# A change to a kernel

A Trainium2 kernel in raw Bass. Each change is traced through the code before it is run; then its result is given, and at the end why.

## The inputs

The reference program's inputs, by name, type and shape:

~~~text
x: float32 [16, 128, 256]
ctx_1024: float32 [16, 128, 256]
mask_1x1xSxS2_ik0: int32 [1, 1, 128, 128]
mask_BxS2_bk0: bool [16, 128]
L0_xattn_wq_w: float32 [256, 256]
L0_xattn_wq_b: float32 [256]
L0_xattn_wk_w: float32 [256, 256]
L0_xattn_wk_b: float32 [256]
L0_xattn_wv_w: float32 [256, 256]
L0_xattn_wv_b: float32 [256]
L0_xattn_out_w: float32 [256, 256]
L0_xattn_out_b: float32 [256]
L0_ffn_w_gate: float32 [8, 256]
L0_ffn_w1: float32 [8, 256, 128]
L0_ffn_w2: float32 [8, 128, 256]
L0_ffn_w3: float32 [8, 256, 128]
L0_ffn_sw1: float32 [256, 256]
L0_ffn_sw2: float32 [256, 256]
L0_ffn_sw3: float32 [256, 256]
L0_ffn_expert_bias: float32 [8]
L1_ffn_router_kernel_DE: float32 [256, 8]
L1_ffn_kernel_gating_EDF: float32 [8, 256, 512]
L1_ffn_kernel_up_EDF: float32 [8, 256, 512]
L1_ffn_kernel_down_EFD: float32 [8, 512, 256]
L2_xattn_Wq: float32 [256, 256]
L2_xattn_bq: float32 [256]
L2_xattn_Wk: float32 [256, 256]
L2_xattn_bk: float32 [256]
L2_xattn_Wv: float32 [256, 256]
L2_xattn_bv: float32 [256]
L2_xattn_Wo: float32 [256, 256]
L2_xattn_bo: float32 [256]
L2_ffn_kernel: float32 [256, 256]
L2_ffn_bias: float32 [256]
L2_ffn_a: float32 [256, 16]
L2_ffn_b: float32 [16, 256]
L3_xattn_Wk1: float32 [256, 256]
L3_xattn_Wq1: float32 [256, 256]
L3_xattn_Wv1: float32 [256, 256]
L3_xattn_Wk2: float32 [256, 256]
L3_xattn_Wq2: float32 [256, 256]
L3_xattn_Wv2: float32 [256, 256]
L3_xattn_W1: float32 [256, 256]
L3_xattn_b1: float32 [256]
L3_xattn_W2: float32 [256, 256]
L3_xattn_b2: float32 [256]
L3_xattn_gamma: float32 [256]
L3_xattn_beta: float32 [256]
L3_ffn_gate_w: float32 [8, 256]
L3_ffn_w1: float32 [8, 1024, 256]
L3_ffn_w2: float32 [8, 256, 1024]
L3_ffn_w3: float32 [8, 1024, 256]
~~~

## The kernel

This version passes the check below. Parts that the changes do not touch are left out, as marked.

~~~python
from contextlib import ExitStack
import concourse.bass as bass
from concourse import mybir
P = 128
TILES = 16
T = 4
GROUPS = TILES // T
STREAMS = 2
TS = T // STREAMS
FIRST = TILES - T
D = 256
KC = D // P
H = 16
HD = D // H
E = 8
# ... lines 16 to 24 left out
VW = 2 * HD
HIDS = {1: 512, 3: 1024}
PAIRBLK = [4 * (b + 1) for b in range(4)]
PRW = sum(4 * n * HD for n in PAIRBLK)
# ... lines 29 to 37 left out
ds = bass.ds
# ... lines 39 to 45 left out
class BankPlan:
# ... lines 47 to 50 left out
    def phase(self, keys, turns, ring=None):
        if ring is not None:
# ... lines 53 to 68 left out
        plan = {key: (b, base, per[b], k) for key, (b, base, k) in table.items()}
# ... lines 70 to 72 left out
def job(plan, key, turn):
    b, base, per, k = plan[key]
    return b, turn * per + (base + k + 1)
class Waits:
    def __init__(self, engine):
        self.engine = engine
        self.plan = None
    def at_least(self, sem, plan, key, turn, more):
        b, n = job(plan, key, turn)
        _, base, _, k = plan[key]
        if self.plan is not plan:
            self.plan, self.had = plan, {}
        if self.had.get(b, -1) < base + k + more:
# ... lines 86 to 93 stand in the diff
    pre = bp.phase([("wab", 0), ("wab", 1), ("bo",)], 1)
    k1 = [("cT", 0), ("cT", 1), ("kT", 0), ("kT", 1)] + [("v", t) for t in range(T)]
    k1 += [("xT0", 0), ("xT0", 1), ("qT", 0), ("qT", 1)]
    UNITS = 2 * T
    att_order = []
    for n in range(UNITS + 4):
        att_order += [(a, n - lag) for a, lag in (("s", 0), ("p", 2), ("v", 3)) if 0 <= n - lag < UNITS]
        if n >= 5 and n % 2 == 1:
            att_order.append(("o", (n - 5) // 2))
    for a, i in att_order:
        if a in ("s", "p"):
            k1 += [(a, i, 0), (a, i, 1)]
        elif a == "o":
            k1.append(("o", i))
        elif i % 2 == 0:
            k1.append(("acc", "oT", i // 2))
    k1 += [("aT", 0), ("aT", 1)] + [("xo", t) for t in range(T)] + [("xT1", 0), ("xT1", 1), ("lg",)]
    ffn_steps = []
    for i in range(T + 3):
        if i < T:
            ffn_steps.append(("up", i))
        if 2 <= i < T + 2:
            ffn_steps.append(("hT", i - 2))
        if i >= 3:
            ffn_steps.append(("down", i - 3))
# ... lines 119 to 127 stand in the diff
    jr1 = bp.phase([("dn",)], 1)
    j2 = bp.phase(l1_keys, 1)
    def moe_steps(h, kind):
        ups = [(0, c) for c in range(h)] + [(1, c) for c in range(h)]
        downs = [(1, c) for c in range(h)] + [(0, c) for c in range(h)]
        steps = []
        for n in range(2 * h):
            if kind != "end":
                if n == h - 1:
                    steps.append(("xsT", 1))
                if n == 2 * h - 1:
                    steps.append(("xsT", 0))
            if kind != "end" or ups[n][0] == 0:
                steps.append(("up",) + ups[n])
            if kind != "start" or downs[n][0] == 0:
                steps.append(("down",) + downs[n])
        return steps
    def moe_keys(steps):
        keys = []
        for s in steps:
            if s[0] == "down":
                if s[2] == 0:
                    keys.append(("acc", "y", s[1]))
            else:
                keys.append(s)
# ... lines 153 to 172 left out
    at = k3.index(("xT7", 0))
    j3 = bp.phase(k3[:at] + front3 + k3[at:] + [("lg1",), ("rk",)], GROUPS - 1)
    j3e = bp.phase(k3 + [("lg1",), ("rk",)], 1)
    moe[3] = moe_plan(HIDS[3])
    ctx = ExitStack()
    with ctx:
        def sb(name, shape, dt=F32):
            return ctx.enter_context(nc.sbuf_tensor(name, shape, dt))
        sems = {}
        def sem(name):
            if name not in sems:
                sems[name] = ctx.enter_context(nc.semaphore(name))
            return sems[name]
        bank = [ctx.enter_context(nc.psum_tensor(f"bank{b}", [P, 512], F32)) for b in range(8)]
        bank_full = [sem(f"bank_full{b}") for b in range(8)]
        bank_empty = [sem(f"bank_empty{b}") for b in range(8)]
# ... lines 189 to 201 left out
        causal16 = sb("causal16", [P, H, H])
# ... lines 203 to 207 left out
        keymask8 = sb("keymask8", [P, TILES * P // 4], I32)
        Wr0 = sb("w_router0", [P, KC, E])
        Wr = {1: sb("w_router1", [P, KC, E]), 3: sb("w_router3", [P, KC, E])}
        IDX = sb("slot_index", [P, TILES * 2], U32)
        IDXG = sb("slot_index_group", [P, T * 2], U32)
        IDXP = sb("slot_index_gather", [P, 2, T * 2], U32)
        CW = sb("combine_weight", [P, TILES * 2])
        CWP = sb("combine_weight_group", [P, T * 2])
        WREG = sb("weights", [P, 9984])
        BIG = sb("work", [P, 12288])
        KB, SB = 3, 4
        kEO = BIG[:, 0:2048].rearrange("p (c a n) -> p c a n", c=KC, a=2)
# ... lines 220 to 227 stand in the diff
        CG2 = sb("ctx_rows_layer1", [P, T, D])
        NA = sb("norm_rows_layer1", [P, T, D])
        PRDA = sb("products_dve", [P, 4 * H * HD])
        PAR = sb("head_parity", [P, 2])
        CKM = sb("k_bias_by_parity", [P, KC, 2])
        LGA = sb("router0_logits", [P, TILES * E])
        cT = sb("ctx_cols", [P, KC, T * P])
        kT = sb("k_cols", [P, KC, T * P])
        qT = sb("q_cols", [P, KC, T * P])
        XN = sb("norm_rows", [P, T, D])
        xT = sb("norm_cols", [P, KC, T * P])
        AO = sb("att_rows", [P, T, D])
        aT = sb("att_cols", [P, KC, T * P])
        OT = BIG[:, 11776:12288]
        V0 = sb("v_rows", [P, T, H, VW])
        SPAN = sb("span", [P, H, P])
# ... lines 244 to 252 left out
        MX16 = sb("row_max16", [P, T * H])
        RC16 = sb("row_rec16", [P, T * H])
# ... lines 255 to 267 left out
        jrow_i = BIG[0:1, 4096:4096 + MOE_TILES * E].bitcast(I32)
# ... lines 269 to 282 left out
        LORA_A = BIG[0:16, 3072:3072 + D]
        LORA_B = BIG[0:16, 3072 + D:3072 + 2 * D]
        WB = [BIG[:, 6144 * u:6144 * (u + 1)] for u in range(2)]
        SG0 = BIG[:, 7168:8704].rearrange("p (b n) -> p b n", b=len(RING))
        HB0 = BIG[:, 8704:9472].rearrange("p (b n) -> p b n", b=3)
        HT0 = BIG[:, 9472:10240].rearrange("p (b n) -> p b n", b=3)
        S16 = EXTRA[:, 0:1024].rearrange("p (t h k) -> p t h k", t=T, h=H)
        S16b = EXTRA[:, 1024:2048].rearrange("p (t h k) -> p t h k", t=T, h=H)
        O16 = EXTRA[:, 2048:3072].rearrange("p (t n) -> p t n", t=T)
        DIAG = 2 * E * E + E
        XE = BIG[:, 0:KC * E * DIAG].rearrange("p (c n) -> p c n", c=KC)
        OHS = BIG[:, 2176:2688].rearrange("p (a n) -> p a n", a=2 * T)
        OWS = BIG[:, 2688:3200].rearrange("p (t n) -> p t n", t=T)
        OWT = BIG[:, 3200:3712].rearrange("p (t n) -> p t n", t=T)
        GT = BIG[:, 3712:4224]
        SGR = BIG[:, 4224:5248].rearrange("p (t k n) -> p t k n", t=T, k=2)
        HR = BIG[:, 5248:6272].rearrange("p (a n) -> p a n", a=2 * T)
        HS = BIG[:, 6272:6336]
        EO = BIG[:, 6336:6592]
# ... lines 302 to 307 left out
        SC2 = BIG[:, 0:512].rearrange("p (t k) -> p t k", t=T)
        PT2 = BIG[:, 512:1024].rearrange("p (t k) -> p t k", t=T)
        V2 = BIG[:, 1024:2048].rearrange("p (t n) -> p t n", t=T)
        V4 = BIG[:, 2048:3072].rearrange("p (t n) -> p t n", t=T)
        V3 = BIG[:, 3072:4096].rearrange("p (t n) -> p t n", t=T)
        k4T = BIG[:, 4096:5120].rearrange("p (c n) -> p c n", c=KC)
        IN3 = BIG[:, 5120:6144].rearrange("p (t n) -> p t n", t=T)
        N1 = BIG[:, 6144:7168].rearrange("p (t n) -> p t n", t=T)
        N2 = BIG[:, 7168:8192].rearrange("p (t n) -> p t n", t=T)
        R3 = BIG[:, 8192:9216].rearrange("p (t n) -> p t n", t=T)
        hT3 = BIG[:, 9216:10240].rearrange("p (c n) -> p c n", c=KC)
        hTt = BIG[:, 10240:11264].rearrange("p (c n) -> p c n", c=KC)
        N2B = BIG[:, 11264:12288].rearrange("p (t n) -> p t n", t=T)
        YA = [buf[:, 0:2 * T * D].rearrange("p (a n) -> p a n", n=D) for buf in (EXTRA, BIG)]
# ... lines 322 to 327 left out
        def per_tile(ps, n=D):
            return ps[:, 0:TS * n].rearrange("p (t n) -> p t n", t=TS)
        xstream = lambda g, u: X[:, ds((T * g + TS * u) * D, TS * D)]
# ... lines 331 to 337 left out
        R0 = lambda i, n=E: BIG[:, 10240 + TILES * E * i:10240 + TILES * E * i + TILES * n].rearrange("p (t e) -> p t e", t=TILES)
        R0CMP = [BIG[:, 1024 * i:1024 * (i + 1)] for i in range(2)]
        xg = lambda g, t: X[:, ds((T * g + t) * D, D)]
        xgroup = lambda g: X[:, ds(g * T * D, T * D)].rearrange("p (t n) -> p t n", t=T)
        def bc(ap, n):
            return ap.unsqueeze(len(ap.shape)).to_broadcast(list(ap.shape) + [n])
        def rep(ap, n, at=1):
            s = list(ap.shape)
            return ap.unsqueeze(at).to_broadcast(s[:at] + [n] + s[at:])
        consts = [(maski, mask_qk), (keymask8[:, :].bitcast(U8), mask_bk.partition_broadcast(P)),
                  (ebias[:, :], ins["ebias"].partition_broadcast(P)),
                  (Wr0[:, :, :], ins["wr0"]), (Wr[1][:, :, :], ins["wr1"]), (Wr[3][:, :, :], ins["wr3"]),
# ... lines 350 to 358 left out
        def score_products(tt, dst, t, k):
            nk = PAIRBLK[k]
            q = NQ[:, t, :].rearrange("p (h d) -> p h d", h=H)
            kv = CG2[:, t, :].rearrange("p (k d) -> p k d", k=H)
            return tt(dst.rearrange("p (h k d) -> p h k d", h=4, d=HD), rep(q[:, 4 * k:4 * k + 4, :], nk, 2), rep(kv[:, 0:nk, :], 4), ALU.mult)
        def value_products(tt, dst, t, k):
            nk = PAIRBLK[k]
            vt = CG2[:, t, :].rearrange("p (k d) -> p d k", k=H)
            return tt(dst.rearrange("p (h d k) -> p h d k", h=4, d=HD), rep(S16b[:, t, 4 * k:4 * k + 4, 0:nk], HD, 2), rep(vt[:, :, 0:nk], 4), ALU.mult)
        block = ctx.enter_context(nc.Block())
        @block.sync
        def _(sp):
            def load_x(g, name):
                sp.dma_start(xgroup(g), x_in[ds(g * T, T), :, :].rearrange("t p n -> p t n")).then_inc(sem(name), 16)
# ... lines 373 to 378 left out
            sp.dma_start(CG2[:, :, :], ctx_in[0:T, :, :].rearrange("t p n -> p t n")).then_inc(sem("ctx2_loaded"), 16)
# ... lines 380 to 386 left out
            def ctx_loads():
                b, n = job(j1, ("cT", 1), 0)
                sp.wait_ge(bank_full[b], n + 1)
                sp.dma_start(CG[:, :, :], ctx_in[T:2 * T, :, :].rearrange("t p n -> p t n")).then_inc(sem("ctx_loaded"), 16)
                with sp.Fori(1, GROUPS - 1) as g:
                    b, n = job(jf, ("cT", 1), g)
                    sp.wait_ge(bank_full[b], n)
                    sp.dma_start(CG[:, :, :], ctx_in[ds((g + 1) * T, T), :, :].rearrange("t p n -> p t n")).then_inc(sem("ctx_loaded"), 16)
                    sp.wait_ge(sem("normed_l1"), 2 * g)
                    sp.dma_start(CG2[:, :, :], ctx_in[ds(g * T, T), :, :].rearrange("t p n -> p t n")).then_inc(sem("ctx2_loaded"), 16)
# ... lines 397 to 399 left out
                sp.wait_ge(sem("normed_l1"), 2 * last)
                sp.dma_start(CG2[:, :, :], ctx_in[last * T:GROUPS * T, :, :].rearrange("t p n -> p t n")).then_inc(sem("ctx2_loaded"), 16)
# ... lines 402 to 405 left out
            def experts(layer):
# ... lines 407 to 410 left out
                def load_up(u, j):
                    e = sp.value_load(tile_e[0:1, ds(j, 1)], min_val=0, max_val=E - 1)
                    sp.dma_start(WB[u][:, 0:split], wsrc[ds(e, 1), :, 0:split].rearrange("a p n -> p (a n)")).then_inc(sem(f"up_loaded{u}"), 16)
                def load_down(u, j):
                    e = sp.value_load(tile_e[0:1, ds(j, 1)], min_val=0, max_val=E - 1)
                    sp.dma_start(WB[u][:, split:width], wsrc[ds(e, 1), :, split:width].rearrange("a p n -> p (a n)")).then_inc(sem(f"down_loaded{u}"), 16)
                def load_rows(u, j):
                    r = sp.value_load(tile_r[0:1, ds(j, 1)], min_val=0, max_val=SPARE)
                    sp.dma_start(XS[:, u, :], xs_dram[ds(r * SLOT, SLOT), :]).then_inc(sem(f"rows_loaded{u}"), 16)
                def filled(plan, turn, key):
                    b, n = job(plan, key, turn)
                    sp.wait_ge(bank_full[b], n + 1)
                    sp.sem_inc(sem("sp_passed"), 1)
                def store(plan, turn, u, j, i):
# ... lines 425 to 427 left out
                    b, n = job(plan, ("acc", "y", u), turn)
                    sp.wait_ge(bank_empty[b], n + 1)
                    sp.sem_inc(sem("sp_passed"), 1)
                    r = sp.value_load(tile_r[0:1, ds(j, 1)], min_val=0, max_val=SPARE)
                    sp.dma_start(ys_dram[ds(r * SLOT, SLOT), :], YS[:, u, :]).then_inc(sem(f"y_stored{u}"), 16)
                first, start, loop, end = (moe[layer][kind][1] for kind in ("first", "start", "loop", "end"))
                def pair(plan, turn, i, before, more):
# ... lines 435 to 437 left out
                    filled(plan, turn, ("up", 0, h - 1))
# ... lines 439 to 443 left out
                    if more:
                        filled(plan, turn, ("xsT", 0))
                        load_rows(0, 2 * i + 4)
                        filled(plan, turn, ("up", 1, h - 1))
# ... lines 448 to 475 left out
            b, n = job(j3f, ("cT", 1), 0)
            sp.wait_ge(bank_full[b], n + 1)
            sp.dma_start(CG[:, :, :], ctx_in[T:2 * T, :, :].rearrange("t p n -> p t n")).then_inc(sem("ctx_loaded"), 16)
            with sp.Fori(0, GROUPS - 2) as i:
                b, n = job(j3, ("cT", 1), i)
                sp.wait_ge(bank_full[b], n + 1)
                sp.dma_start(CG[:, :, :], ctx_in[ds((i + 2) * T, T), :, :].rearrange("t p n -> p t n")).then_inc(sem("ctx_loaded"), 16)
# ... lines 483 to 488 left out
            with sp.Fori(0, GROUPS) as g:
                sp.wait_ge(sem("x_final"), PRIMED + g + 1)
                sp.dma_start(out[ds(g * T, T), :, :].rearrange("t p n -> p t n"), xgroup(g)).then_inc(sem("out_stored"), 16)
            sp.wait_ge(sem("out_stored"), 16 * GROUPS)
        @block.tensor
        def _(pe):
# ... lines 495 to 528 left out
            def logits(plan, g, name, w, src=xT):
                ps, b = fill(plan, g, (name,))
                for t in range(T):
                    for c in range(KC):
                        last = mm(ps[:, t * E:(t + 1) * E], src[:, c, t * P:(t + 1) * P], w[:, c, :], c == 0, c == KC - 1)
                last.then_inc(bank_full[b], 1)
            def list_ranks(plan, g, turn):
                ps, b = fill(plan, g, ("rk",))
                pe.wait_ge(sem("selected"), turn + 1)
                for t in range(T):
                    for s in range(t + 1):
                        mm(ps[:, t * E:(t + 1) * E], tri[:, :] if s == t else ones[:, :], SEL[:, s, :], s == 0, s == t)
                for s in range(T):
                    last = mm(ps[:, T * E:(T + 1) * E], ones[:, :], SEL[:, s, :], s == 0, s == T - 1)
                last.then_inc(bank_full[b], 1)
            def layer1_logits(plan, turn, g):
                pe.wait_ge(sem("normed_l1"), 2 * g + 2)
# ... lines 546 to 548 left out
                logits(plan, turn, "lg1", Wr[1], kT)
            def phase1(plan, turn, g, prev):
# ... lines 551 to 599 left out
                            last = mm(ps_o[32 * c:32 * c + 32, blk * P:(blk + 1) * P], V0[:, t, 4 * blk + c, :], PT[:, u, h, :])
                        if j == 1:
                            last.then_inc(bank_full[b_o], 1)
                for t in range(T):
                    ready(plan, turn, ("o", t))
                turn_rows(plan, turn, "aT", AO)
                ready(plan, turn, ("aT", 0))
                ready(plan, turn, ("aT", 1))
                rows1(plan, turn, "xo", W0["o"], aT)
                if prev is not None:
                    layer1_logits(plan, turn, prev)
                pe.wait_ge(sem("normed"), 2 * g + 2)
# ... lines 612 to 622 stand in the diff
                        last.then_inc(bank_full[b], 1)
                    elif s == "hT":
                        ready(plan, turn, ("up", i))
                        ps, b = fill(plan, turn, ("hT", i))
                        for a in range(2):
                            last = pe.transpose(ps[:, a * P:(a + 1) * P], HB0[:, i % 3, a * P:(a + 1) * P], ident[:, :])
                        last.then_inc(bank_full[b], 1)
                    else:
                        ps, b = fill(plan, turn, ("acc", "y", t))
                        ready(plan, turn, ("hT", i))
                        for a in range(2):
# ... lines 634 to 641 stand in the diff
                mm(ps[:, 0:E], ones[:, :], SEL[:, 0, :]).then_inc(bank_full[b], 1)
                pe.wait_ge(sem("first_rows_spread"), 2)
                ps, b = fill(jr0, 0, ("gt",))
                for e in range(E):
                    for c in range(KC):
                        last = mm(ps[:, 0:256], XE[:, c, P * e:P * e + P], W13[:, c, 256 * e:256 * e + 256],
                                  e == 0 and c == 0, e == E - 1 and c == KC - 1)
                last.then_inc(bank_full[b], 1)
                ready(jr0, 0, ("gt",))
            def routed(g):
                pe.wait_ge(sem("pairs_built"), g + 1)
                ps, b = fill(jr, g, ("ow",))
# ... lines 654 to 672 left out
            def experts(layer, i, kind, turn, before, before_turn):
# ... lines 674 to 676 left out
                up = {u: WB[u][:, 0:KC * 2 * hc * P].rearrange("p (c n) -> p c n", c=KC) for u in range(2)}
                dn = {u: WB[u][:, KC * 2 * hc * P:KC * 2 * hc * P + hc * D].rearrange("p (c n) -> p c n", c=hc) for u in range(2)}
                def emptied_before(key):
                    b, n = job(before, key, before_turn)
                    pe.wait_ge(bank_empty[b], n + 1)
                ybank = {}
                for s in steps:
# ... lines 684 to 687 left out
                    elif s[0] == "up":
# ... lines 689 to 695 left out
                        for a in range(2):
                            for j in range(2):
                                c = 2 * s[2] + j
                                for k in range(KC):
                                    last = mm(ps[:, (2 * a + j) * P:(2 * a + j + 1) * P], up[u][:, k, (a * hc + c) * P:(a * hc + c + 1) * P],
                                              xsT[:, u, k, :], k == 0, k == KC - 1)
                        last.then_inc(bank_full[b], 1)
                    else:
# ... lines 704 to 706 left out
                        if u == 0:
                            ready(plan, turn, ("up", 0, s[2]))
                        else:
                            emptied_before(("up", 1, s[2]))
# ... lines 711 to 721 left out
            def phase3(plan, turn, g, following, front_only=False):
# ... lines 723 to 825 left out
                if following is not None:
# ... lines 827 to 829 left out
                logits(plan, turn, "lg1", Wr[3])
                list_ranks(plan, turn, g + GROUPS)
                if following is not None:
# ... lines 833 to 845 left out
            phase1(j1, 0, 0, None)
            with pe.Fori(0, GROUPS - 1) as n:
                phase1(jf, n, n + 1, n)
            routed_start()
            with pe.Fori(0, GROUPS) as g:
                routed(g)
            routed_end()
            layer1_logits(j2, 0, GROUPS - 1)
            list_ranks(j2, 0, GROUPS - 1)
# ... lines 855 to 864 left out
            phase3(j3f, 0, 0, None, True)
            with pe.Fori(0, GROUPS - 1) as g:
                phase3(j3, g, g, g + 1)
            phase3(j3e, 0, GROUPS - 1, None)
            all_experts(3)
        @block.scalar
        def _(act):
            fulls = Waits(act)
            def full(plan, g, key):
                b = fulls.at_least(bank_full, plan, key, g, 1)
                return bank[b], b
            def copy_cols(plan, g, name, dst, bias=None):
                for m in range(KC):
                    ps, b = full(plan, g, (name, m))
                    if bias is None:
                        act.activation(dst[:, m, :], ps[:, :], ACT.Copy).then_inc(bank_empty[b], 1)
                    else:
                        act.activation(dst[:, m, :], ps[:, :], ACT.Identity, bias=col_bias[:, bias, m:m + 1]).then_inc(bank_empty[b], 1)
            def phase1(plan, turn, g, prev):
# ... lines 884 to 889 left out
                for t in range(T):
                    ps, b = full(plan, turn, ("v", t))
                    act.activation(V0[:, t, :, 0:HD], ps[:, 0:D].rearrange("p (h d) -> p h d", h=H), ACT.Copy).then_inc(bank_empty[b], 1)
                copy_cols(plan, turn, "xT0", xT)
                copy_cols(plan, turn, "qT", qT, CQ0)
                for n in range(UNITS + 4):
                    if n >= 5 and n % 2 == 1:
                        ps, b = full(plan, turn, ("acc", "oT", (n - 5) // 2))
                        act.activation(OT[:, :], ps[:, :], ACT.Copy).then_inc(bank_empty[b], 1)
# ... lines 899 to 902 left out
                            ps, b = full(plan, turn, ("s", n, x))
                            for h in range(4 * x, 4 * x + 4):
                                last = act.activation(SC[:, u, h, :], ps[:, (h % 4) * P:(h % 4 + 1) * P], ACT.Exp, bias=MX[:, 32 + 8 * u + h:33 + 8 * u + h])
                            last.then_inc(bank_empty[b], 1)
                    if 2 <= n < UNITS + 2:
                        i = n - 2
                        for x in range(2):
                            ps, b = full(plan, turn, ("p", i, x))
                            act.activation(PT[:, i % KB, 4 * x:4 * x + 4, :], ps[:, :].rearrange("p (h k) -> p h k", h=4), ACT.Copy).then_inc(bank_empty[b], 1)
                    if n == L1_SHIFT and prev is not None:
                        exps16(prev)
                copy_cols(plan, turn, "aT", aT)
# ... lines 915 to 922 stand in the diff
                        ps, b = full(plan, turn, ("up", i))
                        for a in range(2):
                            last = act.activation(SG0[:, b, a * P:(a + 1) * P], ps[:, a * 256:a * 256 + P], ACT.Silu)
                        last.then_inc(sem("silu_rows"), 1)
# ... lines 927 to 934 stand in the diff
            def routed(g):
                ps, b = full(jr, g, ("ow",))
                act.activation(OWT, ps[:, :].rearrange("p (t n) -> p t n", t=T), ACT.Copy).then_inc(bank_empty[b], 1)
                for t in range(T):
                    ps, b = full(jr, g, ("gu", t))
                    act.activation(SGR[:, t, :, :], ps[:, :].rearrange("p (k n) -> p k n", k=2)[:, :, 0:HID0], ACT.Silu).then_inc(sem("routed_silu"), 1)
            def exps16(g):
                act.wait_ge(sem("shifted16"), g + 1)
                act.activation(EXTRA[:, 1024:2048], EXTRA[:, 1024:2048], ACT.Exp).then_inc(sem("probs16"), 1)
            def router_exps(turn):
                act.wait_ge(sem("router_in"), 2 * turn + 1)
                act.activation(small[:, 1, :], small[:, 1, :], ACT.Exp).then_inc(sem("router_exp"), 1)
                act.wait_ge(sem("router_in"), 2 * turn + 2)
                act.activation(small[:, 8, 0:T], small[:, 8, 0:T], ACT.Exp).then_inc(sem("router_exp"), 1)
            def experts(layer, i, kind, turn):
                steps, plan = moe[layer][kind]
                h = HIDS[layer] // P // 2
                for s in steps:
                    if s[0] == "up":
                        ps, b = full(plan, turn, s)
                        act.activation(SG[:, b, :], ps[:, 0:256], ACT.Silu).then_inc(sem("silu_slots"), 1)
                    elif s[0] == "down" and s[2] == h - 1:
# ... lines 957 to 960 left out
                        act.activation(YS[:, u, :], ps[:, 0:D], ACT.Copy).then_inc(bank_empty[b], 1)
            def phase3(plan, turn, g, following, front_only=False):
                def copy(name, u, dst):
                    ps, b = full(plan, turn, (name, u))
                    act.activation(dst, per_chunk(ps), ACT.Copy).then_inc(bank_empty[b], 1)
# ... lines 966 to 973 left out
                def turned_probs(name):
                    for u in streams:
                        ps, b = full(plan, turn, (name, u))
                        act.activation(tiles(PT2, u), per_tile(ps, P), ACT.Copy).then_inc(bank_empty[b], 1)
# ... lines 978 to 1000 left out
                for u in streams:
                    ps, b = full(plan, turn, ("v3", u))
                    act.activation(tiles(V3, u), per_tile(ps), ACT.Copy).then_inc(bank_empty[b], 1)
# ... lines 1004 to 1013 left out
                if following is not None:
# ... lines 1015 to 1017 left out
                router_exps(g + GROUPS)
            act.wait_ge(sem("const_loaded"), 16 * len(consts))
            phase1(j1, 0, 0, None)
            with act.Fori(0, GROUPS - 1) as n:
                phase1(jf, n, n + 1, n)
            router0_exp()
            with act.Fori(0, GROUPS) as g:
                routed(g)
            exps16(GROUPS - 1)
            copy_cols(j2, 0, "xT3", kT)
            router_exps(GROUPS - 1)
# ... lines 1029 to 1034 left out
            phase3(j3f, 0, 0, None, True)
            with act.Fori(0, GROUPS - 1) as g:
                phase3(j3, g, g, g + 1)
            phase3(j3e, 0, GROUPS - 1, None)
            all_experts(3)
        @block.vector
        def _(dve):
            step = [0, 0, 0]
            turn_of = [0]
            def d(ins):
                ins.then_inc(sem("dve_step"), 1)
                step[2] += 1
                return ins
            def settle(but=0):
                dve.wait_ge(sem("dve_step"), turn_of[0] * step[1] + (step[0] + step[2] - but))
            def alone():
                dve.sem_inc(sem("dve_passed"), 1)
            def enter(turn, per):
                turn_of[0], step[1], step[2] = turn, per, 0
            def leave(turns):
                assert step[2] == step[1], f"steps of a turn: {step[2]}"
                step[0] += step[1] * turns
                turn_of[0], step[1], step[2] = 0, 0, 0
            fulls, empties = Waits(dve), Waits(dve)
            def full(plan, g, key):
                b = fulls.at_least(bank_full, plan, key, g, 1)
                return bank[b], b
# ... lines 1062 to 1075 left out
            def norm_apply(src, dst, count, last=None, which=range(T), stream=""):
                dve.wait_ge(sem("rstd" + stream), count)
                for t in which:
                    i = dve.tensor_scalar(dst(t), src(t), MV[:, t, 0:1], RS[:, t:t + 1], ALU.subtract, ALU.mult)
                    if t < which[-1] or last is None:
# ... lines 1081 to 1105 left out
            def phase1(plan, turn, g, prev):
                norm(lambda t: xg(g, t), lambda t: XN[:, t, :], 1e-5, 2 * g + 1, "normed")
                pieces = [] if prev is None else layer1_pieces(prev)
                marks = {p: n + 1 for n, p in enumerate(pieces) if isinstance(p, str)}
                def some(count):
                    for _ in range(count):
                        while pieces and isinstance(pieces[0], str):
                            pieces.pop(0)
                        if pieces:
                            pieces.pop(0)()
                def until(mark):
                    while mark in pieces:
                        p = pieces.pop(0)
                        if not isinstance(p, str):
                            p()
                def maxima(i):
                    for x in range(2):
                        ps, b = full(plan, turn, ("s", i, x))
                        at = 32 + 8 * (i % SB) + 4 * x
                        last = dve.tensor_reduce(MX[:, at:at + 4], ps[:, :].rearrange("p (h k) -> p h k", h=4), AX, ALU.max, negate=True)
                    last.then_inc(sem("maxima"), 1)
                def norm_out(t):
                    ps, b = full(plan, turn, ("o", t))
                    o = ps[:, :].rearrange("p (h d) -> p h d", h=H)
                    r = RC[:, H * (t % 2):H * (t % 2) + H]
                    d(dve.reciprocal(r, o[:, :, HD]))
                    settle()
                    tt(AO[:, t, :].rearrange("p (h d) -> p h d", h=H), o[:, :, 0:HD], bc(r, HD), ALU.mult).then_inc(bank_empty[b], 1)
                some(L1_FRONT)
                for n in range(UNITS):
                    maxima(n)
                    some(L1_STEP)
                    if n == L1_SHIFT:
# ... lines 1139 to 1141 left out
                some(L1_STEP)
                norm_out(T - 3)
                some(L1_STEP)
                norm_out(T - 2)
                some(L1_STEP)
                norm_out(T - 1)
                until("end")
                dve.wait_ge(sem("x_biased"), g + 1)
                for t in range(T):
                    ps, b = full(plan, turn, ("xo", t))
                    tt(xg(g, t), xg(g, t), ps[:, 0:D], ALU.add).then_inc(bank_empty[b], 1)
                for t in range(T):
                    evacuated(plan, turn, ("xo", t))
                alone()
# ... lines 1156 to 1161 stand in the diff
                    tt(xg(g, t), xg(g, t), ps[:, 0:D], ALU.add).then_inc(bank_empty[b], 1)
                for i in range(T):
                    ps, b = full(plan, turn, ("up", i))
                    dve.wait_ge(sem("silu_rows"), T * g + (i + 1))
                    pair = ps[:, :].rearrange("p (a n) -> p a n", a=2)
                    tt(HB0[:, i % 3, :].rearrange("p (a n) -> p a n", a=2), pair[:, :, P:2 * P],
# ... lines 1168 to 1175 stand in the diff
                    evacuated(plan, turn, ("acc", "y", t))
                settle()
            def router0():
                l = LGA[:, :].rearrange("p (t e) -> p t e", t=TILES)
                d(dve.tensor_reduce(MX[:, 0:TILES], l, AX, ALU.max))
                settle()
                tt(R0(0), l, bc(MX[:, 0:TILES], E), ALU.subtract).then_inc(sem("router0_in"), 1)
                dve.wait_ge(sem("logits_exp"), 1)
                d(dve.tensor_reduce(MX[:, TILES:2 * TILES], R0(0), AX, ALU.add))
                settle()
                d(dve.reciprocal(RC[:, 0:TILES], MX[:, TILES:2 * TILES]))
                settle()
                d(tt(R0(1), R0(0), bc(RC[:, 0:TILES], E), ALU.mult))
                settle()
                d(tt(R0(2), R0(1), rep(ebias[:, :], TILES), ALU.add))
                settle()
                d(dve.tensor_reduce(R0(3, 4), R0(2).rearrange("p t (a b) -> p t a b", b=2), AX, ALU.add))
                rank(R0(3, 4), 4, lower4, R0(4, 4), TILES, *R0CMP)
# ... lines 1194 to 1243 left out
            def routed(g):
                eo = EO[:, ds(g * 2 * T * E, 2 * T * E)].rearrange("p (a e) -> p a e", e=E)
                src = SRC[:, ds(g * 2 * T * E, 2 * T * E)].rearrange("p (a e) -> p a e", e=E)
                d(tt(OHS.rearrange("p a (e s) -> p a e s", e=E), bc(eo, E), rep(src, E, 2), ALU.mult))
                settle()
                tt(OWS.rearrange("p t (k n) -> p (t k) n", k=2), OHS, bc(WV[:, ds(g * 2 * T, 2 * T)], E * E), ALU.mult).then_inc(sem("pairs_built"), 1)
# ... lines 1250 to 1262 left out
            def score_sum(t, k, part):
                return dve.tensor_reduce(S16[:, t, 4 * k:4 * k + 4, 0:PAIRBLK[k]], part.rearrange("p (h k d) -> p h k d", h=4, d=HD), AX, ALU.add)
            def value_sum(t, k, part):
                return dve.tensor_reduce(O16[:, t, 64 * k:64 * k + 64].rearrange("p (h d) -> p h d", h=4),
                                         part.rearrange("p (h d k) -> p h d k", h=4, d=HD), AX, ALU.add)
            def layer1_pieces(g):
                rows_t = lambda t: xg(g, t)
                prob = EXTRA[:, 1024:2048].rearrange("p (a k) -> p a k", k=H)
                o = EXTRA[:, 2048:3072].rearrange("p (a d) -> p a d", d=HD)
                x = X[:, ds(g * T * D, T * D)]
                pieces = []
                def own(t, product, total):
                    part = lambda k: PRD[k % 2][:, 0:4 * PAIRBLK[k] * HD]
                    def multiply(k):
                        settle(1 if k < 2 else 0)
                        d(product(tt, part(k), t, k))
                    def reduce(k, but):
                        settle(but)
                        d(total(t, k, part(k)))
# ... lines 1282 to 1298 stand in the diff
                    norm_apply(rows_t, lambda t: NQ[:, t, :], 2 * g + 1, "normed", stream="_l1")
# ... lines 1300 to 1306 stand in the diff
                def largest():
                    settle()
                    d(dve.tensor_reduce(MX16[:, :], prob, AX, ALU.max))
                def shift():
                    settle()
                    tt(prob, prob, bc(MX16[:, :], H), ALU.subtract).then_inc(sem("shifted16"), 1)
                def total():
                    dve.wait_ge(sem("probs16"), g + 1)
                    d(dve.tensor_reduce(MX16[:, :], prob, AX, ALU.add))
                def inverse():
# ... lines 1317 to 1323 stand in the diff
                    settle()
                    d(tt(x, x, EXTRA[:, 2048:3072], ALU.add))
                def out_stats():
                    settle()
                    alone()
                    norm_stats(rows_t, 1e-5, stream="_l1")
                def out_rows():
# ... lines 1331 to 1345 stand in the diff
                ps, b = full(plan, turn, ("lg1",))
                dve.tensor_copy(sm(2), ps[:, 0:T * E].rearrange("p (t e) -> p t e", t=T)).then_inc(bank_empty[b], 1)
            def lists(plan, plan_turn, g, turn, of_probs):
                evacuated(plan, plan_turn, ("lg1",))
                d(dve.tensor_reduce(MX[:, 0:T], sm(2), AX, ALU.max))
                settle()
                tt(sm(1), sm(2), bc(MX[:, 0:T], E), ALU.subtract).then_inc(sem("router_in"), 1)
                rank(sm(2), E, lower8, RANK[:, :, :])
                dve.tensor_scalar(SEL[:, :, :], RANK[:, :, :], 2.0, None, ALU.is_lt).then_inc(sem("selected"), 1)
                d(dve.tensor_scalar(OH[:, :, 0, :], RANK[:, :, :], 0.0, None, ALU.is_equal))
                d(dve.tensor_scalar(OH[:, :, 1, :], RANK[:, :, :], 1.0, None, ALU.is_equal))
                dve.wait_ge(sem("router_exp"), 2 * turn + 1)
# ... lines 1358 to 1378 left out
                cw = CW[:, ds(g * 2 * T, 2 * T)].rearrange("p (t k) -> p t k", k=2)
# ... lines 1380 to 1382 left out
                ps, b = full(plan, plan_turn, ("rk",))
# ... lines 1384 to 1392 left out
                d(dve.tensor_copy(IDX[:, ds(g * 2 * T, 2 * T)], small[:, 12, 0:2 * T]))
                dve.tensor_copy(IDXG[:, :], small[:, 12, 0:2 * T]).then_inc(sem("slots_found"), 1)
                evacuated(plan, plan_turn, ("rk",))
# ... lines 1396 to 1435 left out
            def experts(layer, i, kind, turn):
# ... lines 1437 to 1440 left out
                for s in steps:
                    if s[0] == "xsT":
                        rows_out(plan, turn, s[1])
                    elif s[0] == "up":
# ... lines 1445 to 1459 left out
            def combine(g, turn, u=0):
                d(dve.tensor_copy(CWP[:, :], CW[:, ds(g * 2 * T, 2 * T)]))
# ... lines 1462 to 1466 left out
            def phase3(plan, turn, g, following, front_only=False):
# ... lines 1468 to 1507 left out
                d(dve.tensor_copy(KM, keymask8[:, ds(g * (T * P // 4), T * P // 4)].bitcast(U8)))
# ... lines 1509 to 1511 left out
                for u in streams:
                    ps, b = full(plan, turn, ("s2", u))
                    km = KM[:, u * TS * P:(u + 1) * TS * P]
                    half = BIG[:, TS * P * u:TS * P * (u + 1)]
# ... lines 1516 to 1590 left out
                if following is not None:
# ... lines 1592 to 1594 left out
                lists(plan, turn, g, g + GROUPS, False)
# ... lines 1596 to 1630 left out
            for h in range(H):
# ... lines 1632 to 1640 left out
            step[0], step[2] = step[2], 0
            dve.wait_ge(sem("x0_loaded"), 16)
            def straight(body):
                step[1] = 0
                body()
                step[0], step[2] = step[0] + step[2], 0
            straight(lambda: phase1(j1, 0, 0, None))
            with dve.Fori(0, GROUPS - 1) as n:
                enter(n, STEPS["phase1"])
                phase1(jf, n, n + 1, n)
            leave(GROUPS - 1)
            straight(routed_start)
            with dve.Fori(0, GROUPS) as g:
                enter(g, STEPS["routed"])
                routed(g)
            leave(GROUPS)
            routed_end()
            def last_layer1():
# ... lines 1659 to 1662 left out
                lists(j2, 0, GROUPS - 1, GROUPS - 1, True)
# ... lines 1664 to 1668 left out
            straight(lambda: phase3(j3f, 0, 0, None, True))
            with dve.Fori(0, GROUPS - 1) as g:
                enter(g, STEPS["phase3"])
                phase3(j3, g, g, g + 1)
            leave(GROUPS - 1)
            straight(lambda: phase3(j3e, 0, GROUPS - 1, None))
            straight(plan_tiles)
            all_experts(3)
            with dve.Fori(0, GROUPS // 2) as i:
                enter(i, STEPS["last"])
# ... lines 1679 to 1690 left out
        def _(pool):
# ... lines 1692 to 1718 left out
                                                in_=rows[:, t, :], in_offset=None).then_inc(sem("rows_sent"), 16)
            def gather(g, turn, u=0):
                pool.tensor_copy(IDXP[:, u, :], IDX[:, ds(g * 2 * T, 2 * T)]).then_inc(sem("gather_index"), 1)
                pool.wait_ge(sem("gather_index"), turn + 1)
                alone()
                for t in range(T):
                    for k in range(2):
                        pool.indirect_dma_start(out=YA[u][:, 2 * t + k, :], out_offset=None, in_=ys_dram,
                                                in_offset=bass.IndirectOffsetOnAxis(ap=IDXP[:, u, 2 * t + k:2 * t + k + 1], axis=0)).then_inc(sem(f"rows_gathered{u}"), 16)
            def phase1(plan, turn, g, prev, sent=None):
                power(2 * g + 1)
                if prev is not None:
# ... lines 1731 to 1760 stand in the diff
                def front(g):
                    powers(7 * g + 1)
                    x_bias_streams(g, 5 * g + 1, BO2)
                if front_only:
                    front(g)
                    return
                if following is not None:
                    pool.wait_ge(sem("combined"), T * (g + 1))
                    gather(following, g + 1)
                powers(7 * g + 2)
                x_bias_streams(g, 5 * g + 2, BF2)
                powers(7 * g + 3)
# ... lines 1773 to 1785 left out
                if following is not None:
# ... lines 1787 to 1827 left out
            sel(head_of[:, :], [[-HD, 8]], 0, 1, 0.0)
            sel(causal[:, :], [[-1, P]], 0, 1, -1e30)
            sel(causal16[:, :, :], [[1, H], [-1, H]], 0, 0, -1e30)
# ... lines 1831 to 1834 left out
            pool.affine_select(out=head_of[:, :], in_=head_of[:, :], pattern=[[HD, 8]], compare_op=ALU.is_ge, fill=0.0,
                               base=HD - 1, channel_multiplier=-1).then_inc(sem("masks_built"), 1)
            pool.wait_ge(sem("masks_built"), 1)
            pool.wait_ge(sem("score_bias_ready"), 1)
            phase1(j1, 0, 0, None)
            pool.wait_ge(sem("lists_zeroed"), 16 * zrows.shape[0])
            phase1(jf, 0, 1, 0)
            with pool.Fori(0, GROUPS - 2) as n:
                phase1(jf, n + 1, n + 2, n + 1, n)
            scatter(GROUPS - 2, NA)
            layer1(GROUPS - 1)
# ... lines 1846 to 1850 left out
            phase3(j3f, 0, 0, None, True)
            with pool.Fori(0, GROUPS - 1) as g:
                phase3(j3, g, g, g + 1)
            phase3(j3e, 0, GROUPS - 1, None)
# ... lines 1855 to 1861 left out
def kernel(**inputs):
# ... lines 1863 to 1865 left out
    A = {k: np.asarray(v) for k, v in inputs.items()}
# ... lines 1867 to 1883 left out
    F = "L0_ffn_"
    gate = np.concatenate([A[F + "w1"], A[F + "sw1"].T.reshape(D, 2, HID0).transpose(1, 0, 2)])
    up = np.concatenate([A[F + "w3"], A[F + "sw3"].T.reshape(D, 2, HID0).transpose(1, 0, 2)])
    down = np.concatenate([A[F + "w2"], A[F + "sw2"].T.reshape(2, HID0, D)])
    w13 = np.stack([gate, up], axis=1).transpose(2, 0, 1, 3).reshape(D, E0 * 2 * HID0)
    arrays["w13"] = kc(w13)
    arrays["w2"] = down.transpose(1, 0, 2)
    def experts(gate, up, down):
        hid = gate.shape[2]
        gu = np.concatenate([gate, up], axis=2).reshape(E, KC, P, 2 * hid).transpose(0, 2, 1, 3).reshape(E, P, -1)
# ... lines 1894 to 1905 left out
~~~

## The check

Each version is built for the chip and then run in the instruction-level simulator with its race detector on. The run must end, and the outputs must be finite and agree with the reference within bounds. A version can fail by a data race, a semaphore race, a deadlock, NaN or inf, wrong values, a read of memory that it has not written, or a refusal by the build. The simulator fills memory that was never written with NaN and refuses most reads of bytes that still belong to an earlier tile.

## Change 1, to the kernel above

~~~diff
--- before.py
+++ after.py
@@ -86,8 +86,8 @@
             self.had[b] = base + k + more
             self.engine.wait_ge(sem[b], n + more)
         return b
-L1_FRONT, L1_STEP, L1_SHIFT = 10, 4, 4
-STEPS = {"phase1": 121, "routed": 1, "layer1": 96, "phase3": 133, "last": 16}
+L1_FRONT, L1_STEP, L1_SHIFT = 10, 4, 5
+STEPS = {"phase1": 141, "routed": 1, "layer1": 96, "phase3": 133, "last": 16}
 def build(nc, ins, out):
     x_in, ctx_in, mask_qk, mask_bk = ins["x"], ins["ctx"], ins["mask_qk"], ins["mask_bk"]
     bp = BankPlan()
@@ -119,9 +119,11 @@
     for s, i in ffn_steps:
         k1.append(("acc", "y", i) if s == "down" else (s, i))
     l1_keys = [("xT3", 0), ("xT3", 1), ("lg1",), ("rk",)]
+    k1.remove(("lg",))
+    at, mid = k1.index(("xT1", 0)), k1.index(("up", 2))
+    k1f = k1[:at] + l1_keys[0:3] + k1[at:mid] + [("rk",)] + k1[mid:] + [("lg",)]
+    k1.append(("lg",))
     j1 = bp.phase(k1, 1)
-    at = k1.index(("xT1", 0))
-    k1f = k1[:at] + l1_keys[0:3] + k1[at:] + [("rk",)]
     jf = bp.phase(k1f, GROUPS - 1)
     jr0 = bp.phase([("cnt",), ("gt",)], 1)
     jr = bp.phase([("ow",)] + [("gu", t) for t in range(T)] + [("hs",)], GROUPS)
@@ -220,8 +222,6 @@
         SBIAS = BIG[:, 2048:3072].bitcast(BF16).rearrange("p (r c a k) -> p r c a k", r=4, c=KC, a=2)
         SC = BIG[:, 3072:3072 + 1024 * SB].rearrange("p (b h k) -> p b h k", b=SB, h=8)
         PT = BIG[:, 7168:7168 + 1024 * KB].rearrange("p (b h q) -> p b h q", b=KB, h=8)
-        PR = [BIG[:, 10240 + 4 * HD * sum(PAIRBLK[:k]):10240 + 4 * HD * sum(PAIRBLK[:k + 1])] for k in range(3)]
-        PR.append(sb("products_last_block", [P, 4 * H * HD])[:, :])
         ZERO = sb("zero", [P, D])
         NBG = sb("key_penalty", [P, T * P])
         CG = sb("ctx_rows", [P, T, D])
@@ -612,11 +612,12 @@
                 turn_rows(plan, turn, "xT1", XN)
                 ready(plan, turn, ("xT1", 0))
                 ready(plan, turn, ("xT1", 1))
-                logits(plan, turn, "lg", Wr0)
                 pe.wait_ge(sem("w1_loaded"), 16 * (len(w1loads) - len(W0)))
                 for s, i in ffn_steps:
                     t, p = i, PAIR
                     if s == "up":
+                        if i == 2 and prev is not None:
+                            list_ranks(plan, turn, prev)
                         ps, b = fill(plan, turn, ("up", i))
                         for c in range(KC):
                             last = mm(ps[:, :], xT[:, c, t * P:(t + 1) * P], W13[:, c, p * 512:(p + 1) * 512], c == 0, c == KC - 1)
@@ -634,8 +635,7 @@
                             last = mm(ps[:, 0:D], HT0[:, i % 3, a * P:(a + 1) * P], W2[:, 2 * p + a, :],
                                       a == 0, a == 1)
                         last.then_inc(bank_full[b], 1)
-                if prev is not None:
-                    list_ranks(plan, turn, prev)
+                logits(plan, turn, "lg", Wr0)
             def routed_start():
                 pe.wait_ge(sem("choices_counted"), 1)
                 ps, b = fill(jr0, 0, ("cnt",))
@@ -915,8 +915,8 @@
                 if prev is not None:
                     copy_cols(plan, turn, "xT3", kT)
                 copy_cols(plan, turn, "xT1", xT)
-                ps, b = full(plan, turn, ("lg",))
-                act.activation(LGA[:, ds(g * T * E, T * E)], ps[:, 0:T * E], ACT.Copy).then_inc(bank_empty[b], 1)
+                if prev is not None:
+                    router_exps(prev)
                 for i in range(T + 2):
                     if i < T:
                         t, p = i, PAIR
@@ -927,8 +927,8 @@
                     if i >= 2:
                         ps, b = full(plan, turn, ("hT", i - 2))
                         act.activation(HT0[:, (i - 2) % 3, :], ps[:, 0:256], ACT.Copy).then_inc(bank_empty[b], 1)
-                if prev is not None:
-                    router_exps(prev)
+                ps, b = full(plan, turn, ("lg",))
+                act.activation(LGA[:, ds(g * T * E, T * E)], ps[:, 0:T * E], ACT.Copy).then_inc(bank_empty[b], 1)
             def router0_exp():
                 act.wait_ge(sem("router0_in"), 1)
                 act.activation(R0(0), R0(0), ACT.Exp).then_inc(sem("logits_exp"), 1)
@@ -1156,6 +1156,7 @@
                 norm(lambda t: xg(g, t), lambda t: XN[:, t, :], 1e-5, 2 * g + 2, "normed")
                 if prev is not None:
                     logits_out(plan, turn)
+                    lists(plan, turn, prev, prev, True)
                 dve.wait_ge(sem("x_loaded"), 16 * (GROUPS - 1))
                 def add_y(t):
                     ps, b = full(plan, turn, ("acc", "y", t))
@@ -1168,8 +1169,6 @@
                        SG0[:, b, :].rearrange("p (a n) -> p a n", a=2), ALU.mult).then_inc(bank_empty[b], 1)
                     if i > 1:
                         add_y(i - 2)
-                if prev is not None:
-                    lists(plan, turn, prev, prev, True)
                 add_y(T - 2)
                 add_y(T - 1)
                 for t in reversed(range(T)):
@@ -1282,17 +1281,6 @@
                     for step in (lambda: multiply(0), lambda: multiply(1), lambda: reduce(0, 1), lambda: multiply(2),
                                  lambda: reduce(1, 1), lambda: multiply(3), lambda: reduce(2, 1), lambda: reduce(3, 1)):
                         pieces.append(step)
-                def pools(t, n, total):
-                    def reduce(k):
-                        if k == 0:
-                            dve.wait_ge(sem("products"), 4 * g + (n + 1))
-                        i = total(t, k, PR[k])
-                        if k < 3:
-                            d(i)
-                        else:
-                            i.then_inc(sem("products_used"), 1)
-                    for step in (lambda: reduce(0), lambda: reduce(1), lambda: reduce(2), lambda: reduce(3)):
-                        pieces.append(step)
                 def query_stats():
                     norm_stats(rows_t, 1e-5, stream="_l1")
                 def query():
@@ -1300,7 +1288,6 @@
                     dve.wait_ge(sem("ctx2_loaded"), 16 * (g + 1))
                     dve.wait_ge(sem("normed_l1"), 2 * g + 1)
                 def scale():
-                    dve.wait_ge(sem("products_used"), 4 * g + 2)
                     settle()
                     sv, sbv = EXTRA[:, 0:1024].rearrange("p (t n) -> p t n", t=T), EXTRA[:, 1024:2048].rearrange("p (t n) -> p t n", t=T)
                     d(dve.scalar_tensor_tensor(sbv, sv, float(HD) ** -0.5, rep(causal16[:, :, :].rearrange("p h k -> p (h k)"), T), ALU.mult, ALU.add))
@@ -1317,7 +1304,6 @@
                     settle()
                     d(dve.reciprocal(RC16[:, :], MX16[:, :]))
                 def divide():
-                    dve.wait_ge(sem("products_used"), 4 * g + 4)
                     settle()
                     d(tt(o, o, bc(RC16[:, :], HD), ALU.mult))
                 def add():
@@ -1331,15 +1317,11 @@
                     dve.wait_ge(sem("norm_rows_free"), g + PRIMED)
                     norm_apply(rows_t, lambda t: NA[:, t, :], 2 * g + 2, "normed", stream="_l1")
                 pieces += [query_stats, query]
-                own(1, score_products, score_sum)
-                pools(0, 0, score_sum)
-                own(3, score_products, score_sum)
-                pools(2, 1, score_sum)
+                for t in range(T):
+                    own(t, score_products, score_sum)
                 pieces += [scale, largest, shift, "shifted", total, inverse]
-                own(1, value_products, value_sum)
-                pools(0, 2, value_sum)
-                own(3, value_products, value_sum)
-                pools(2, 3, value_sum)
+                for t in range(T):
+                    own(t, value_products, value_sum)
                 pieces += [divide, add, out_stats, out_rows, "end"]
                 return pieces
             def logits_out(plan, turn):
@@ -1731,30 +1713,12 @@
                     power(2 * prev + 1, "_l1")
                     if sent is not None:
                         scatter(sent, NA)
-                    pool.wait_ge(sem("normed_l1"), 2 * prev + 1)
-                    pool.wait_ge(sem("ctx2_loaded"), 16 * (prev + 1))
-                    products(prev, 0)
-                    products(prev, 1)
                 x_bias(g)
                 if prev is not None:
-                    products(prev, 2)
-                    products(prev, 3)
                     power(2 * prev + 2, "_l1")
                 power(2 * g + 2)
-            def products(g, n):
-                if n == 2:
-                    pool.wait_ge(sem("probs16"), g + 1)
-                if n >= 1:
-                    pool.wait_ge(sem("products_used"), 4 * g + n)
-                for k in range(4):
-                    last = (score_products if n < 2 else value_products)(pool.tensor_tensor, PR[k], 2 * (n % 2), k)
-                last.then_inc(sem("products"), 1)
             def layer1(g):
                 power(2 * g + 1, "_l1")
-                pool.wait_ge(sem("normed_l1"), 2 * g + 1)
-                pool.wait_ge(sem("ctx2_loaded"), 16 * (g + 1))
-                for n in range(4):
-                    products(g, n)
                 power(2 * g + 2, "_l1")
                 scatter(g, NA)
             def phase3(plan, turn, g, following, front_only=False):
~~~

### Trace

1. Hunks in order.
 - `L1_SHIFT` goes from 4 to 5 and `STEPS["phase1"]` from 121 to 141.
 - Bank plan: `("lg",)` moves to the end of `k1` and `k1f`, and `("rk",)` goes before `("up", 2)`.
 - `PR` disappears: BIG columns 10240:11776 and the buffer `products_last_block`.
 - PE: `logits(... "lg" ...)` moves to the end of phase1, and `list_ranks` goes before `up` 2.
 - ACT: `router_exps(prev)` goes before the Silu loop, and the LGA copy goes last.
 - DVE: `lists` goes before the `up` loop.
 - DVE `pools` is removed, with its waits on `products` and `products_used`. `own` now runs for t = 0..3, for scores and for values.
 - Pool: `products` is removed, with its waits on `normed_l1`, `ctx2_loaded`, `probs16` and `products_used`.

2. Is 141 right? `own` has 8 pieces, each one `d(...)`. Two more tiles, twice, give 4 × 8 = 32 new steps. Each `pools` call had three `d(i)` (k < 3), and four calls make 12 removed. 121 + 32 − 12 = 141. Moving `lists` does not change the count. The assertion in `leave` and the target of `settle` agree with the code.

3. Does PE fill in plan order? `k1f` is `k1[:at]`, xT3 0/1, lg1, xT1 0/1, up0, up1, rk, up2, hT0, up3, hT1, then the hT and acc keys, and lg. `ffn_steps` starts up0, up1, up2, hT0, up3, hT1, down0. PE issues `list_ranks` when `i == 2`, ahead of `fill(... ("up", i))`, and `logits` last. With `prev is None` there is no rk, and plan j1 has none either. The orders match.

4. Can the banks block? `SG0` is BIG 7168:8704, 1536 columns, cut into `len(RING)` parts of 256, so the ring has 6 banks if the parts are 256 wide, as `SG0[:, b, a * P:(a + 1) * P]` with a = 0, 1 suggests. Taking acc keys as outside the ring (the allocator is left out):
 - up0 takes the bank of xo3, emptied by DVE before `lists`.
 - up1 and rk take those of xT3 0 and 1, emptied by ACT before `router_exps`.
 - up2 takes that of lg1, emptied by `logits_out`.
 - hT3 takes that of rk, which DVE empties before its `up` loop.
 - lg takes that of up2, emptied by the DVE multiply.
 No fill ahead of rk waits for work that DVE or ACT does after `lists`.

5. Does the router exchange cycle? DVE increments `router_in`, then `selected`, then waits `router_exp >= 2 * turn + 1`. ACT has only the xT3 and xT1 copies ahead of that exp. The first depends on layer1 rows and the second on `normed`, and DVE produced both before `lists`. PE passes up0 and up1 without ACT's Silu, waits `selected`, fills rk, and DVE's `full(... ("rk",))` is met. With turn = 0 the values are 1 and 2; with turn 2, 5 and 6. The semaphores keep their order, because the last group still comes after the loop.

6. Shift at 5: does ACT wait on DVE while DVE waits on ACT? Pieces up to "shifted" number 2 + 32 + 3 = 37. DVE takes 10, then 4 at each n = 0..5, giving 34, and the rest by `until`. ACT at n = 5 first copies oT 0, does scores 5 and `p` 3, then waits `shifted16`. Later, DVE `total` waits `probs16`, which ACT gives without needing anything later from DVE. The DVE lines 1139 to 1141 are left out, but both engines use the same constant. No cycle appears.

7. Do the new `own` calls race with themselves? `multiply(0)` of the next tile writes PRD[0], last read by `reduce(2)`. `settle(1)` leaves only `reduce(3)` open, which reads PRD[1]. `multiply(1)` leaves only `multiply(0)` open. `multiply(2)` and `multiply(3)` settle fully. `reduce(0, 1)` leaves only `multiply(1)` open. Other `d` steps between pieces only strengthen these waits. This matters, as the Trainium skill (VectorE) warns that the drain does not make a same-engine read-after-write safe. The first tile reads NQ[:, 0] after `normed_l1 >= 2 * g + 1` in `query`, and CG2 after `ctx2_loaded`. `scale` and `divide` settle fully, covering all S16 and O16 columns that `pools` used to write. The first value tile follows `total` and `inverse`, after the `probs16` wait.

8. Do removed waits leave something unordered? Pool no longer reads CG2, NQ or S16b, so its waits go with its work. SP reloads CG2 after `normed_l1 >= 2 * g`, which DVE's `out_rows` raises after all value products have settled. `x_bias(g)` also ran without products in the first turn, so it does not owe its order to them. `power(2 * prev + 2, "_l1")` still follows it, and DVE waits `x_biased` only after `until("end")`.

9. Does earlier `lists` overwrite IDXG while the old scatter reads it? Pool runs `scatter(sent, NA)` early in its turn. `out_rows` waits `norm_rows_free >= g + PRIMED` before writing NA, and it runs before `lists` as well. The increment itself stands in left-out lines; its name and the NA reuse tie it to the scatter. The scratch of `rank` is left out too.

10. Late `lg`: is xT still valid? The next writer is ACT in the next turn's xT0 copy, and ACT has by then waited `full(... ("lg",))`, raised by the last logits matmul. That closes the reuse of xT.

11. Late LGA: does `router0` read the last group's logits before ACT copies them? The reduction is `d(dve.tensor_reduce(MX[:, 0:TILES], l, AX, ALU.max))`. Formerly a later reuse of lg's bank ordered the copy ahead of DVE's last adds. Now lg follows `down` on PE, so those adds do not cover it. The ending `evacuated(plan, turn, ("acc", "y", t))` and `settle()` do not name lg. The order must come from the start of `routed_start` on DVE, which is left out. If it waits on lg's bank_empty the read is safe; if not, it is a race. The printed lines cannot establish either.

12. Weighing: counts, bank order, router handshake and double buffers close. Removing `PR` frees memory, and no printed line still names it. The riskiest access is the LGA read of step 11, with its closing wait in an unseen place; elsewhere this code waits explicitly for each value read across engines. No printed line produces a certain fault, so the forecast is a pass, with a data race as the alternative.

Verdict before the run: it passes the check (chance of passing: 64 in 100).

### Result

The version read memory that it had not written, or went out of bounds.

~~~text
RuntimeError: Attempt to read data for sbuf tensor router0_logits (id: 40) accessed memory that's partially uninitialized
~~~

## Trying a fix

Step 11 found this fault: `router0_logits` (id 40) is `LGA`, and "partially uninitialized" fits the last group's columns, still uncopied by ACT. The repair must make DVE wait for the last `lg` copy; `router0`, the only printed reader, is the narrowest place.

~~~diff
--- before.py
+++ after.py
@@ -1176,4 +1176,6 @@
                 settle()
             def router0():
+                b, n = job(jf, ("lg",), GROUPS - 2)
+                dve.wait_ge(bank_empty[b], n + 1)
                 l = LGA[:, :].rearrange("p (t e) -> p t e", t=TILES)
                 d(dve.tensor_reduce(MX[:, 0:TILES], l, AX, ALU.max))
~~~

The `jf` loop has turns 0 to 2, so `GROUPS - 2` names its last one, and `n + 1` is the count that SP and PE use for an emptied bank. ACT reaches that copy needing only PE, so no cycle forms. `STEPS` and `settle` are untouched. The risk left is a hidden race, in left-out lines of `routed_start` or the scratch of `rank`, or another reader of `LGA` there; that is the smaller chance. Chance of passing: 85 in 100.

The patched version passed the check.

The run confirms that the missing wait was the fault and that nothing else fails this check; the patched version was not run on a chip. The start of `routed_start` is left out, but the message and the passing patch show that no sufficient wait stood there. The patch cures it: the wait orders DVE after the last `lg` copy, once, ahead of the first read in `router0`. The try's words "needing only PE" are too narrow: on the way to that copy PE also waits for banks that DVE empties in its multiplies of `up`. DVE issues these before `router0`, so there is still no cycle. It gives up only the overlap of that copy with the start of `router0`; the late `lg` and the early `lists` stay.

## Why change 1 failed

The deciding rule comes from the code and the message: a read that needs bytes which another engine writes must be ordered after that write, for example by a wait on it or on a later compute instruction of the writing engine. In the passing kernel ACT copied `LGA` before the Silu loop, and DVE waited `silu_rows`, raised by later ACT instructions. A chip is exposed too: the Trainium skill's architecture page calls unsynced concurrent access to the same memory a real hazard, and experts could be chosen from whatever bytes those columns held (not run).

The trace in hindsight. Step 11 found the right place and then declined to decide: "The printed lines cannot establish either." The printed lines gave the weight: the end of phase1 has no wait on `lg`, and `router0` opens with the reduction of `l`, with no wait before it.

Step 12 then closed the question by "elsewhere this code waits explicitly for each value read across engines". That gave no support here. The old read of `LGA` relied on ACT's order before `silu_rows`, or on reuse of lg's bank as step 11 says, and no printed line waited for the copy by name. A removed implicit order with no added wait should have turned the forecast to a failure.

The named alternative, a data race, is the same missing order. It surfaced as an unwritten read because the last group's columns had not yet been written. The counts of steps 2, 4 and 6 hold on a recount, and the patched version passed with them unchanged.

To carry over. When a producer is moved later on its engine, list every reader on other engines and find the wait that followed the old position; if it was a semaphore of a later instruction that now comes earlier, the reader needs another wait that is ordered after the producer, such as one on the producer itself.
